# A change to a kernel

A Trainium2 kernel in raw Bass for eight cores. Each change is traced through the code before it is run; then its result is given, and at the end why.

## The inputs

From the reference program:

~~~python
kernel_name = 'mk_seq_postln_d1_jaxref_2048_8da6fa'
~~~

The reference program's inputs, by name, type and shape, before any split over the cores:

~~~text
L0_attn_x: float32 [8, 4096, 2048]
L0_attn_wq: float32 [2048, 2048]
L0_attn_wk: float32 [2048, 2048]
L0_attn_wv: float32 [2048, 2048]
L0_attn_wu: float32 [2048, 2048]
L0_attn_wo: float32 [2048, 2048]
L0_ffn_sim_matrix: float32 [2048, 16]
L0_ffn_gates: float32 [16]
L0_ffn_q_proj: float32 [16, 2048, 128]
L0_ffn_k_proj: float32 [16, 2048, 128]
L0_ffn_v_proj: float32 [16, 2048, 128]
L0_ffn_o_proj: float32 [16, 128, 2048]
~~~

## The kernel

This version passes the check below. Parts that the changes do not touch are left out, as marked.

~~~python
import contextlib
import math
import numpy as np
import ml_dtypes
import concourse.bass as bass
import concourse.mybir as mybir
from concourse.bass_utils import run_bass_kernel_spmd
F32 = mybir.dt.float32
BF16 = mybir.dt.bfloat16
AF = mybir.ActivationFunctionType
ALU = mybir.AluOpType
AX = mybir.AxisListType
L = 4096
D = 2048
NCH = 16
NH = 16
E = 16
NT = 32
ISC = 1.0 / math.sqrt(128.0)
# ... lines 20 to 22 left out
def build_program():
# ... lines 24 to 30 left out
    oproj_h = nc.dram_tensor("oprojh", [128, E, D], F32,
# ... lines 32 to 41 left out
    y32_s = nc.dram_tensor("y32_s", [D, L], F32, kind="Internal").ap()
    w3_s = nc.dram_tensor("w3_s", [80, L], BF16, kind="Internal").ap()
    identb_h = nc.inline_tensor(np.eye(128, dtype=ml_dtypes.bfloat16),
                                "c_identb").ap()
    identf_h = nc.inline_tensor(np.eye(128, dtype=np.float32),
                                "c_identf").ap()
    causal_np = np.where(np.arange(128)[:, None] >= np.arange(128)[None, :],
                         0.0, NEG).astype(ml_dtypes.bfloat16)
    causal_h = nc.inline_tensor(causal_np, "c_causal").ap()
    selg_np = np.zeros((128, E), dtype=np.float32)
    for h in range(128):
# ... lines 53 to 58 stand in the diff
        np.broadcast_to(np.array([1e-5], np.float32), (128, 1)).copy(),
        "c_cv").ap()
    sel3_np = np.zeros((80, E, 128), dtype=ml_dtypes.bfloat16)
    for h in range(E):
        for part in range(3):
            sel3_np[32 * part + h, h, :] = 1.0
    sel3_h = nc.inline_tensor(sel3_np.reshape(80, E * 128), "c_sel3").ap()
    A = contextlib.ExitStack()
    with A:
        sem = lambda n: A.enter_context(nc.semaphore(n))
        A.enter_context(nc.sbuf_tensor("fence", [128, 106000], BF16))
        top = [16512]
        def at(name, shape, dt=F32, off=None):
            size = 4 if dt == F32 else 2
            for n in shape[1:]:
                size *= n
            size = (size + 31) // 32 * 32
            if off is None:
                off = top[0]
            top[0] = off + size
            return nc.alloc_sbuf_tensor_at(name, shape, dt, offset=off)
# ... lines 80 to 82 left out
        ones128 = at("ones128", [128, 128], BF16)
        onesf = at("onesf", [128, 1])
# ... lines 85 to 92 stand in the diff
        negcs = at("negcs", [1, E])
        sigG = at("sigG", [1, E])
        sigbc = at("sigbc", [128, E])
        wrt = at("wrt", [128, NT, E])
        rt16_off = top[0]
        rt16 = at("rt16", [128, 5, 64])
        simsq = at("simsq", [128, NCH, E], off=rt16_off)
        top[0] = rt16_off + 1280
        rtc = at("rtc", [128, 12])
        rtk = at("rtk", [128, 4, 4])
        ar0_off = top[0]
        mid_off = ar0_off + 65536
        ar1_off = mid_off + 32768
        hi_off = ar1_off + 65536
# ... lines 107 to 111 left out
        arena0 = at("arena0", [128, NCH, D], BF16, off=ar0_off)
# ... lines 113 to 117 left out
        osb = at("osb", [128, 8, 512], off=hi_off)
# ... lines 119 to 123 left out
        assert top[0] <= top_off - 4096
        ou_0 = at("ou_0", [128, NCH, 512], BF16, off=mid_off)
        abuf = at("abuf", [128, 20, 512])
        xs = at("xs", [128, 4, 512])
# ... lines 128 to 135 stand in the diff
        rs1 = at("rs1", [128, 512])
        r128 = at("r128", [128, 512])
        w3r = at("w3r", [80, 512], BF16)
        wmid = at("wmid", [E, 512], BF16)
        wres = at("wres", [E, 512])
        assert top[0] <= top_off
        vtm = at("vtm", [128, NT, 128], BF16, off=mid_off)
        ybf_0 = at("ybf_0", [128, NCH, 256], BF16)
        qfm = at("qfm", [128, L], BF16)
        kfm = at("kfm", [128, L], BF16)
        qacc = at("qacc", [128, 16, 128], off=mid_off)
        ybf_1 = at("ybf_1", [128, NCH, 256], BF16, off=hi_off)
        ybf_2 = at("ybf_2", [128, NCH, 256], BF16)
# ... lines 149 to 163 stand in the diff
        waoT_1 = at("waoT_1", [128, E, 512], BF16, off=hi_off)
# ... lines 165 to 170 left out
        sel3 = at("sel3", [80, E, 128], BF16)
        assert top[0] <= top_off
        with nc.psum_tensor("p0a", [1, 16], F32) as p0a, \
                nc.psum_tensor("p0b", [128, 16], F32) as p0b, \
                nc.psum_tensor("p0c", [128, 16], F32) as p0c:
            pass
        with nc.psum_tensor("pKV", [128, 1024], F32) as pKV, \
                nc.psum_tensor("pP", [128, 3, 1024], F32) as pP:
            pass
        with nc.psum_tensor("pN", [128, 2, 512], F32) as pN, \
                nc.psum_tensor("pQU", [128, 4, 512], F32) as pQU, \
# ... lines 182 to 187 stand in the diff
                nc.psum_tensor("pW", [128, 4, 512], F32) as pW, \
                nc.psum_tensor("pS1", [128, 512], F32) as pS1, \
                nc.psum_tensor("pS2", [128, 512], F32) as pS2:
            pass
        with nc.psum_tensor("pE0", [128, 1024], F32) as pE0, \
                nc.psum_tensor("pE1", [128, 1024], F32) as pE1, \
                nc.psum_tensor("pE2", [128, 1024], F32) as pE2, \
                nc.psum_tensor("pT3", [128, 512], BF16) as pT3:
            pass
        pPE = [pE1, pE2, pE0]
        with nc.psum_tensor("pAO", [128, 512], F32) as pAO, \
                nc.psum_tensor("pL", [128, 512], F32) as pL, \
                nc.psum_tensor("pO2", [128, 2, 512], F32) as pO2, \
                nc.psum_tensor("pSS", [128, 512], F32) as pSS, \
                nc.psum_tensor("pM", [128, 512], F32) as pM, \
                nc.psum_tensor("pS", [128, 2, 512], F32) as pS:
            pass
        def load_arena(e, arena, src, done):
            for g in range(4):
                e.dma_start(arena[:, 4 * g:4 * g + 4, :],
                            fmap(src)[:, 4 * g:4 * g + 4, :]
                            ).then_inc(done, 16)
        s_const = sem("consts_loaded")
        s_p0v = sem("setup_vector_step")
        s_p0s = sem("setup_scalar_step")
# ... lines 213 to 219 stand in the diff
                    (o1x128[:], o1x128_h[:]), (constv[:], cv_h[:]),
                    (identb[:], identb_h[:]), (identf[:], identf_h[:]),
                    (causal[:], causal_h[:])]:
# ... lines 223 to 231 stand in the diff
            e.tensor_scalar(sigG[:], sigG[:], 1.0, None,
# ... lines 233 to 243 left out
            e.tensor_tensor(
                simn[:, :, 0:16], simn[:, :, 0:16],
                simbc[:].rearrange("p (o b) -> p o b", o=1)
                .broadcast_to([128, NCH, E]), ALU.mult).then_inc(s_p0v, 1)
            e.wait_ge(s_p0p, 4)
            e.tensor_scalar(negcs[:], p0a[:], -1.0 / D, None,
                            ALU.mult).then_inc(s_p0v, 1)
# ... lines 251 to 253 left out
            e.tensor_tensor(
                simn[:, :, 0:16], simn[:, :, 0:16],
                simbc[:].rearrange("p (o b) -> p o b", o=1)
# ... lines 257 to 263 stand in the diff
            e.activation(simbc[0:1, :], p0a[:], AF.Sqrt).then_inc(s_p0s, 1)
        def pe_setup(e):
            e.wait_ge(s_p0v, 2)
            for j in range(NCH):
                mm = e.matmul(p0a[:], onesf[:], simsq[:, j, :],
                              start=(j == 0), stop=(j == NCH - 1))
            mm.then_inc(s_p0p, 1)
# ... lines 271 to 276 left out
            for j in range(NCH):
                mm = e.matmul(p0a[:], onesf[:], simn[:, j, 0:16],
                              start=(j == 0), stop=(j == NCH - 1))
            mm.then_inc(s_p0p, 1)
# ... lines 281 to 321 left out
        def po_kv(e):
            def load_x(q):
# ... lines 324 to 326 left out
                for g in range(4):
                    e.dma_start(xb[:, q % 2, 4 * g:4 * g + 4, :],
# ... lines 329 to 335 stand in the diff
                            ).then_inc(s_kx[g], 16)
# ... lines 337 to 383 left out
        def pe_kv(e):
# ... lines 385 to 391 left out
            def project(kind, G, j0, j1):
# ... lines 393 to 395 left out
                for j in range(j0, j1):
                    for nn in range(2):
                        mm = e.matmul(
# ... lines 399 to 402 left out
                if j1 == NCH:
                    mm.then_inc(s_kp if kind == "K" else s_vp, 1)
            def kv(G):
# ... lines 406 to 409 left out
                for h in range(8):
                    hs = slice(h * 128, (h + 1) * 128)
                    mm = e.matmul(pKV[:, hs], ktm[:, G % 3, hs],
# ... lines 413 to 415 left out
                                  skip_group_check=True)
                mm.then_inc(s_kvmm, 1)
# ... lines 418 to 440 left out
        def ac_kv(e):
            def cast_kv(p):
                e.wait_ge(s_kvmm, 32 * p + 32)
                e.activation(
                    KVb[:, 8 * p:8 * p + 8, :].rearrange("p a b -> p (a b)"),
                    pKV[:], AF.Copy).then_inc(s_kvb, 1)
            for G in range(64):
# ... lines 448 to 452 left out
                e.activation(ktm[:, G % 3, :], pP[:, use_of["K", G] % 3, :],
                             AF.Relu, scale=ISC).then_inc(s_kev, 1)
# ... lines 455 to 473 left out
        def pe_qu(e):
# ... lines 475 to 491 left out
            for hc in range(16):
# ... lines 493 to 499 left out
                for grp in range(16):
# ... lines 501 to 516 left out
                    mm.then_inc(s_q if grp < 8 else s_u, 1)
        def ac_qu(e):
            def relu(hc, s):
# ... lines 520 to 523 left out
                e.activation(qsb[:, s % 2, :],
                             pQU[:, (16 * hc + s) % 4, :], AF.Relu,
                             scale=ISC).then_inc(s_qev, 1)
            def square(hc, s):
                x = 8 * hc + s
                e.wait_ge(s_o, x + 1)
                if x >= 2:
                    e.wait_ge(s_n, x - 1)
                e.activation(osq[:, s % 2, :], pO[:, s % 2, :],
                             AF.Square).then_inc(s_osq, 1)
            def inverse(hc, s):
                x = 8 * hc + s
                e.wait_ge(s_iv, x + 1)
                e.activation(inv[:, s % 2, :], inv[:, s % 2, :],
                             AF.Ln).then_inc(s_inv, 1)
                e.wait_ge(s_inv, 2 * x + 1)
                e.activation(inv[:, s % 2, :], inv[:, s % 2, :], AF.Exp,
                             scale=-0.5).then_inc(s_inv, 1)
# ... lines 542 to 560 left out
        def ve_qu(e):
# ... lines 562 to 567 left out
            def scale(hc, s):
                x = 8 * hc + s
                e.wait_ge(s_inv, 2 * x + 2)
                e.tensor_tensor(osb[:, s, :], pO[:, s % 2, :],
                                inv[:, s % 2, :],
                                ALU.mult).then_inc(s_vb, 1)
# ... lines 574 to 603 left out
        s_oul = [sem(f"ou_loaded{i}") for i in range(2)]
# ... lines 605 to 612 stand in the diff
        s_rt = sem("rstd_step")
# ... lines 614 to 622 left out
        s_wts = sem("w_rows_stored")
# ... lines 624 to 727 left out
            store_w(7)
# ... lines 729 to 744 stand in the diff
                            simn[:, s - 3 + g, :],
                            abuf[:, (n - 3 + g) % 20, :],
# ... lines 747 to 756 stand in the diff
                             start=True, stop=True)
                for u in range(4):
                    us = slice(u * 128, (u + 1) * 128)
                    mm = e.matmul(pX[:, u, 16:17], vb1[0:1, us],
                                  onesf[0:1, :], start=True, stop=True)
                mm.then_inc(s_tt, 1)
            def wtrans(p):
                e.wait_ge(s_vu, NVU * p + 27)
                for u in range(4):
                    mm = e.transpose(pXw[:, u * 128:(u + 1) * 128],
                                     wrt[:, 4 * p + u, :], identf[:])
                mm.then_inc(s_wtp, 1)
            e.wait_ge(s_wo, 64)
            for c in range(8):
                e.wait_ge(s_oul[c % 2], 16 * (c // 2) + 16)
                for k in range(16):
# ... lines 773 to 775 left out
                    elif n == 0:
                        e.wait_ge(s_vb, 128)
                        e.wait_ge(s_uev, 128)
                    for j in range(NCH):
                        mm = e.matmul(
                            pW[:, n % 4, :],
# ... lines 782 to 787 stand in the diff
                    if c > 0 and k == 3:
                        ltrans(c - 1)
# ... lines 790 to 819 stand in the diff
                e.activation(rs1[:], rs1[:], AF.Exp,
                             scale=-0.5).then_inc(s_rt, 1)
            def tokens(p):
                e.wait_ge(s_vu, NVU * p + 2)
                e.activation(rtk[:, 2, :], rtk[:, 0, :], AF.Ln,
                             bias=constv[:, 0:1]).then_inc(s_tk, 1)
                e.activation(rtk[:, 3, :], rtk[:, 1, :], AF.Ln,
                             scale=float(D)).then_inc(s_tk, 1)
                e.wait_ge(s_tk, 4 * p + 2)
                e.activation(rtk[:, 2, :], rtk[:, 2, :], AF.Exp,
                             scale=-0.5).then_inc(s_tk, 1)
                e.activation(rtk[:, 3, :], rtk[:, 3, :], AF.Exp,
                             scale=0.5).then_inc(s_tk, 1)
# ... lines 833 to 835 left out
                             AF.Exp).then_inc(s_ex, 1)
# ... lines 837 to 847 stand in the diff
                        elif k == 6:
                            rexp(c - 1)
            for m in range(56, 64):
                p = m % 8
                e.wait_ge(s_ln, 2 * m + 2)
                e.dma_start(
                    fmap(y32_s)[:, 2 * p:2 * p + 2, 7 * 512:8 * 512],
                    abuf[:, (2 * m) % 20:(2 * m) % 20 + 2, :]
                ).then_inc(s_yst[m // 2 % 5], 16)
        def ve_wo(e):
            def add_res(n):
# ... lines 859 to 864 left out
                e.tensor_tensor(abuf[:, n % 20, :], pW[:, n % 4, :],
                                xs[:, n % 4, :], ALU.add).then_inc(s_av, 1)
            def variance(p):
                e.wait_ge(s_lg, 4 * p + 4)
# ... lines 869 to 879 stand in the diff
                if g == 0:
                    e.wait_ge(s_rt, 2 * p + 2)
                e.tensor_tensor(
                    ab, ab, mu1[:].rearrange("p (o n) -> p o n", o=1)
                    .broadcast_to([128, 2, 512]),
                    ALU.subtract).then_inc(s_ln, 1)
                e.wait_ge(s_ln, 2 * m + 1)
                e.tensor_tensor(
                    ab, ab, rs1[:].rearrange("p (o n) -> p o n", o=1)
                    .broadcast_to([128, 2, 512]),
                    ALU.mult).then_inc(s_ln, 1)
# ... lines 891 to 900 left out
            def route(p):
                n = NVU * p + 7
                e.wait_ge(s_tk, 4 * p + 4)
                e.tensor_tensor(rtk[:, 3, :], rtk[:, 3, :], rtk[:, 2, :],
                                ALU.mult).then_inc(s_vu, 1)
# ... lines 906 to 911 left out
                e.tensor_tensor(rtk[:, 3, :], rtk[:, 3, :], rtk[:, 2, :],
                                ALU.mult).then_inc(s_vu, 1)
# ... lines 914 to 943 left out
                e.tensor_tensor(d3(4), d3(1), d3(3),
                                ALU.subtract).then_inc(s_vu, 1)
                e.wait_ge(s_vu, n + 9)
                e.tensor_tensor(d3(2), d3(4), bcc(2),
                                ALU.mult).then_inc(s_vu, 1)
# ... lines 949 to 955 left out
                e.tensor_tensor(d3(3), d3(2), d3(1),
                                ALU.mult).then_inc(s_vu, 1)
                e.tensor_scalar(d3(4), d3(1), -1.0, 1e9, ALU.add,
                                ALU.mult).then_inc(s_vu, 1)
# ... lines 960 to 962 left out
            def route2(p):
                n = NVU * p + 7
                e.wait_ge(s_ex, p + 1)
                e.reduce_sum(col(0), d3(0), axis=AX.X).then_inc(s_vu, 1)
                e.wait_ge(s_vu, n + 17)
                e.reciprocal(rtc[:, 0:4], rtc[:, 0:4]).then_inc(s_vu, 1)
                e.tensor_tensor(d3(2), d3(0), d3(1),
                                ALU.mult).then_inc(s_vu, 1)
                e.wait_ge(s_vu, n + 19)
                e.tensor_tensor(wrt[:, 4 * p:4 * p + 4, :], d3(2), bcc(0),
                                ALU.mult).then_inc(s_vu, 1)
            def w_rows(p):
# ... lines 975 to 980 left out
                e.tensor_tensor(wres[:], pXw[:], w3r[0:16, :],
                                ALU.subtract).then_inc(s_wte, 1)
# ... lines 983 to 986 left out
                e.tensor_tensor(w3r[64:80, :], wres[:], wmid[:],
                                ALU.subtract).then_inc(s_wte, 1)
            e.memset(w3r[:], 0.0)
            for c in range(8):
                for k in range(16):
# ... lines 992 to 994 left out
                    if c > 0:
# ... lines 996 to 1005 left out
                        elif k == 10:
                            w_rows(c - 1)
            add_res(127)
            variance(7)
# ... lines 1010 to 1013 left out
            for g in range(8):
                norm(7, g)
                if g % 2 == 1:
# ... lines 1017 to 1024 stand in the diff
        trans_at = {first_of[1] + 4 + 7 * k: k for k in range(8)}
        trans_at.update({first_of[2] + 4 + 7 * k: 8 + k for k in range(8)})
        def wpart(pi, hf, j, nn):
# ... lines 1028 to 1030 left out
            return (arena0 if pi == 1 else arena1)[:, j, c0:c0 + 512]
        def po_mix(e):
# ... lines 1033 to 1043 stand in the diff
        def steps_of_tile(pi, g):
# ... lines 1045 to 1051 stand in the diff
                e.wait_ge(s_av, 128)
            elif x == 2:
                e.wait_ge(s_wte, WTE * 8)
            elif x == 16:
                e.wait_ge(s_pqb, 64)
            elif x == first_of[1]:
                e.wait_ge(s_pk, 64)
            elif x == first_of[2]:
                e.wait_ge(s_pv, 64)
            if x in trans_at:
                k = trans_at[x]
                src = qtm if k < 8 else ktm2
                e.wait_ge(s_mixs,
                          steps_of_tile(k // 8, 4 * (k % 8) + 3))
                if k > 0:
                    e.wait_ge(s_t3v, k)
                for u in range(4):
                    mm = e.transpose(pT3[:, u * 128:(u + 1) * 128],
                                     src[:, 4 * (k % 8) + u, :],
                                     identb[:])
                mm.then_inc(s_t3, 1)
            e.wait_ge(s_yb[i % 3], 16 * (i // 3 + 1))
# ... lines 1074 to 1079 stand in the diff
                        ybf[i % 3][:, j,
                                   (g % 2) * 128:(g % 2 + 1) * 128],
                        wpart(pi, hf, j, nn),
                        start=(j == 0), stop=(j == NCH - 1))
            mm.then_inc(s_pe, 1)
        def pe_mix(e):
            for x in range(2, len(items)):
                mix_item(e, x)
        def mix(e, x):
# ... lines 1089 to 1093 left out
            if x in trans_at:
                k = trans_at[x]
                dstf = qfm if k < 8 else kfm
                e.wait_ge(s_t3, k + 1)
# ... lines 1098 to 1102 left out
            e.tensor_tensor(
# ... lines 1104 to 1107 left out
                .broadcast_to([128, 8, 128]),
                ALU.mult).then_inc(s_mixs, 1)
            e.wait_ge(s_mixs, n + 1)
            e.reduce_sum(
# ... lines 1112 to 1114 left out
            if hf:
                e.wait_ge(s_mixs, n + 2)
                e.tensor_tensor(accf2[:], accf2[:], part,
                                ALU.add).then_inc(s_mixs, 1)
# ... lines 1119 to 1133 stand in the diff
        s_yl = [sem(f"y_block_loaded{i}") for i in range(4)]
# ... lines 1135 to 1138 left out
        s_hi = sem("shift_row_step")
        s_sT = sem("scores_t")
        s_exp = sem("probs_t")
        s_pva = sem("pv_accumulated")
# ... lines 1143 to 1155 stand in the diff
        SLOTS = 16
        def waoT(c):
            return waoT_1 if c % 2 else waoT_0
# ... lines 1159 to 1171 left out
        def sp_out(e):
# ... lines 1173 to 1181 left out
                ).then_inc(s_yl[n % 4], 16)
# ... lines 1183 to 1188 stand in the diff
            for n in range(3):
# ... lines 1190 to 1194 left out
        def po_out(e):
# ... lines 1196 to 1202 stand in the diff
                        a2[:, (2 * m) % 20:(2 * m) % 20 + 2, :]
# ... lines 1204 to 1206 left out
        def pe_out(e):
            def wait_bank(T, k):
# ... lines 1209 to 1212 left out
                elif prev < n1:
# ... lines 1214 to 1216 left out
            def max_block(T, b):
                u, kb = b // (T + 1), b % (T + 1)
                i = 4 * T + u
                N = 512 if kb < T else (u + 1) * 128
# ... lines 1221 to 1223 left out
                mm = e.matmul(pS[:, b % 2, 0:N],
# ... lines 1225 to 1227 left out
                if kb == T:
                    mm = e.matmul(pS[:, b % 2, N - 128:N], identb[:],
                                  causal[:], start=False, stop=True)
# ... lines 1231 to 1238 stand in the diff
                                  start=True, stop=True)
                mm.then_inc(s_mt, 1)
            def st_block(T, kb):
# ... lines 1242 to 1244 left out
                if kb == 0:
                    e.wait_ge(s_hi, 2 * T + 2)
# ... lines 1247 to 1250 left out
                mm = e.matmul(dst[:, q0:512], ones128[:], m2[:, q0:512],
                              start=False, stop=(kb < 4 * T))
                if kb >= 4 * T:
                    mm = e.matmul(dst[:, q0:q0 + 128], causal[:],
                                  identb[:], start=False, stop=True)
                mm.then_inc(s_sT, 1)
# ... lines 1257 to 1270 left out
            def w_bcast(T, ei):
                if ei < 2:
                    e.wait_ge(s_exp, c0(T + 1) + ei - 1)
                else:
                    e.wait_ge(s_wa, 16 * T + ei - 1)
                if T == 0 and ei == 0:
                    e.wait_ge(s_w3, 32)
                e.matmul(pS[:, ei % 2, :], sel3[:, ei, :],
                         w3[:, T * 512:(T + 1) * 512], start=True,
                         stop=True).then_inc(s_wb, 1)
            def p2_item(T, kb):
                if kb < 4 * T + 4:
# ... lines 1283 to 1305 stand in the diff
            for T in range(9):
                n1 = 4 * (T + 1)
                for k in range(SLOTS):
# ... lines 1309 to 1319 left out
                    if T > 0:
                        c = T - 1
                        n = 16 * c + k
# ... lines 1323 to 1329 stand in the diff
                                e.wait_ge(s_wa, 16 * c + ei + 1)
                            mm = e.matmul(
                                pO2[:, n % 2, :],
                                arena0[:, ei, k * 128:(k + 1) * 128],
                                waoT(c)[:, ei, :],
                                start=(ei == 0), stop=(ei == E - 1))
                            if ei == E - 1:
                                mm.then_inc(s_o2, 1)
                        if T < 8 and k == 5 and ei == 7:
                            shift_rows(T)
                        for b, pos in zip(b_items, at_b):
                            if pos == ei:
                                max_block(T, b)
                        for kb, pos in zip(k_items, at_k):
                            if pos == ei:
                                p2_item(T, kb)
                        for wi, pos in zip(w_items, at_w):
                            if pos == ei:
# ... lines 1348 to 1355 stand in the diff
                idx = c0(T) + b
                u, kb = b // (T + 1), b % (T + 1)
                N = 512 if kb < T else (u + 1) * 128
# ... lines 1359 to 1368 left out
            def shift_rows(T):
# ... lines 1370 to 1372 left out
                e.tensor_copy(m2[0:1, :], pM[0:1, :]).then_inc(s_hi, 1)
                e.wait_ge(s_hi, 2 * T + 1)
                e.tensor_tensor(m2[32:33, :], pM[0:1, :], m2[0:1, :],
                                ALU.subtract).then_inc(s_hi, 1)
            def ao_norm(T):
                e.wait_ge(s_il, 2 * T + 2)
                e.tensor_tensor(aoN[:], pAO[:], invL[:],
                                ALU.mult).then_inc(s_an, 1)
                e.wait_ge(s_an, T + 1)
            def scale(T, ei):
                x = 16 * T + ei
                e.wait_ge(s_wb, x + 1)
                e.tensor_tensor(waoT(T)[:, ei, :], aoN[:],
                                pS[:, ei % 2, :],
                                ALU.mult).then_inc(s_wa, 1)
            def add_res(n):
                e.wait_ge(s_o2, n + 1)
                e.wait_ge(s_yl[n % 4], 16 * (n // 4 + 1))
                if n >= 20:
                    m = n // 2
# ... lines 1393 to 1414 stand in the diff
                    ALU.mult).then_inc(s_vz, 1)
            e.memset(m2[:], 0.0).then_inc(s_m2z, 1)
            for T in range(10):
                n1 = 4 * (T + 1)
                for k in range(SLOTS):
# ... lines 1420 to 1427 stand in the diff
                        block_max(T, b)
# ... lines 1429 to 1432 left out
                    if T < 8:
                        if k == 4:
                            neg_max(T)
                        elif k == 5:
                            shift_rows(T)
                        elif k >= 11:
# ... lines 1439 to 1442 left out
        def ac_out(e):
            def probs(T, kb):
# ... lines 1445 to 1449 left out
                e.activation(pt[:, idx % 6, q0:512],
                             pS[:, (n1 + kb) % 2, q0:512], AF.Exp,
                             scale=ISC).then_inc(s_exp, 1)
            def inv_sum(T):
# ... lines 1454 to 1456 left out
                e.activation(invL[:], pL[:], AF.Ln).then_inc(s_il, 1)
# ... lines 1458 to 1472 stand in the diff
                    e.wait_ge(s_ss, n - 1)
# ... lines 1474 to 1481 stand in the diff
                             scale=-0.5).then_inc(s_rs, 1)
            for T in range(10):
                n1 = 4 * (T + 1)
                for k in range(SLOTS):
                    n = 16 * (T - 1) + k
                    if 1 <= n <= 128 and T > 0:
                        square(n - 1)
                    if T >= 2 and k == 1:
                        rsqrt(T - 2)
# ... lines 1491 to 1498 stand in the diff
        @block.tensor
# ... lines 1500 to 1515 left out
        def _(e):
            ac_setup(e)
# ... lines 1518 to 1523 stand in the diff
            po_kv(e)
# ... lines 1525 to 1565 left out
~~~

## The check

Each version is built for the chip and then run in the instruction-level simulator with its race detector on. The run must end, and the outputs must be finite and agree with the reference within bounds. A version can fail by a data race, a semaphore race, a deadlock, NaN or inf, wrong values, a read of memory that it has not written, or a refusal by the build. The simulator fills memory that was never written with NaN and refuses most reads of bytes that still belong to an earlier tile. The race detector takes semaphore waits and drains, with what follows from them, as order. Queue order serves between TensorE's matmuls and transposes, except in the row-tile case below; on another engine it does not order a compute instruction's write after an earlier compute instruction's read, whatever the distance. It also counts as data races, when nothing orders them, two engines on one PSUM bank and 32-partition quadrant, reads included; two matmuls from different row tiles of one tiling mode into one bank and quadrant; and two Pool instructions in which different Q7 cores both read or both write the same 16 partitions, the cores being counted from each operand's start partition. A wait on an engine's compute instruction covers its earlier compute instructions. Most reads of SBUF or PSUM bytes last written under another tensor's name are refused, padding included.

## Change 1, to the kernel above

~~~diff
--- before.py
+++ after.py
@@ -53,6 +53,9 @@
         if h % 32 < E:
             selg_np[h, h % 32] = 1.0
     selg_h = nc.inline_tensor(selg_np, "c_selg").ap()
+    bm_np = np.zeros((128, 128), dtype=np.float32)
+    bm_np[16::32, :] = 1.0 / D
+    bm_h = nc.inline_tensor(bm_np, "c_bm").ap()
     o1x128_h = nc.inline_tensor(np.ones((1, 128), dtype=np.float32),
                                 "c_o1x128").ap()
     cv_h = nc.inline_tensor(
@@ -85,8 +88,9 @@
         o1x128 = at("o1x128", [1, 128])
         constv = at("constv", [128, 1])
         nc.const_aps.register(F32, 1e-5, constv[:, 0:1])
-        osum = at("osum", [128, E], BF16)
-        osumf = at("osumf", [128, E])
+        bm = at("bm", [128, 128])
+        osum = at("osum", [128, E])
+        omean = at("omean", [128, E])
         simn = at("simn", [128, NCH, 32])
         selg = at("selg", [128, E])
         simbc = at("simbc", [128, E])
@@ -128,8 +132,8 @@
         assert top[0] <= ar1_off + 32768
         ou_1 = at("ou_1", [128, NCH, 512], BF16, off=hi_off)
         ou = [ou_0, ou_1]
-        asq1 = at("asq1", [128, 2, 512], BF16)
-        acp = at("acp", [128, 2, 512], BF16)
+        asq1 = at("asq1", [128, 5, 512], BF16)
+        s2c = at("s2c", [128, 512])
         mu1 = at("mu1", [128, 512])
         musq1 = at("musq1", [128, 512])
         vb1 = at("vb1", [128, 512])
@@ -149,15 +153,17 @@
         ybf = [ybf_0, ybf_1, ybf_2]
         qtm = at("qtm", [128, NT, 128], BF16)
         ktm2 = at("ktm2", [128, NT, 128], BF16)
+        ostg = [at("ostg_0", [128, D], off=ar0_off + 49152),
+                at("ostg_1", [128, D], off=ar0_off + 57344),
+                at("ostg_2", [128, D], off=hi_off + 16384)]
+        top[0] = hi_off + 32768
         wstage = at("wstage", [128, 8, 128], BF16)
         accf1 = at("accf1", [128, 128])
         accf2 = at("accf2", [128, 128])
         assert top[0] <= top_off
-        mu = at("mu", [128, 512], off=mid_off + 8192)
-        rstd = at("rstd", [128, 512])
+        rstd = at("rstd", [128, 512], off=mid_off + 8192)
         aoN = at("aoN", [128, 512])
         invL = at("invL", [128, 512])
-        musq = wrt[:].rearrange("p a b -> p (a b)")
         a2 = at("a2", [128, 20, 512], off=ar1_off)
         waoT_0 = at("waoT_0", [128, E, 512], BF16)
         w3 = at("w3", [80, L], BF16)
@@ -182,6 +188,8 @@
                 nc.psum_tensor("pO", [128, 2, 512], F32) as pO:
             pass
         with nc.psum_tensor("pX", [128, 4, 32], F32) as pX:
+            pass
+        with nc.psum_tensor("pB", [128, 512], F32) as pB:
             pass
         with nc.psum_tensor("pXw", [16, 512], F32) as pXw, \
                 nc.psum_tensor("pR", [128, 512], F32) as pR, \
@@ -213,7 +221,7 @@
         s_p0p = sem("setup_tensor_step")
         def sp_setup(e):
             for dst, src in [
-                    (selg[:], selg_h[:]),
+                    (selg[:], selg_h[:]), (bm[:], bm_h[:]),
                     (simn[:, :, 0:16],
                      sim_h.rearrange("(a p) b -> p a b", p=128)),
                     (sigG[:], gates_h.rearrange("e o -> o e")),
@@ -223,9 +231,10 @@
                 e.dma_start(dst, src).then_inc(s_const, 16)
         def ve_setup(e):
             e.memset(ones128[:], 1.0)
-            e.memset(simn[:, :, 16:32], 0.0)
+            e.memset(simn[:, :, 16:17], 1.0)
+            e.memset(simn[:, :, 17:32], 0.0)
             e.memset(onesf[:], 1.0).then_inc(s_p0v, 1)
-            e.wait_ge(s_const, 128)
+            e.wait_ge(s_const, 144)
             e.tensor_tensor(simsq[:], simn[:, :, 0:16], simn[:, :, 0:16],
                             ALU.mult).then_inc(s_p0v, 1)
             e.wait_ge(s_p0s, 1)
@@ -257,7 +266,7 @@
                 .broadcast_to([128, NCH, E]), ALU.add).then_inc(s_p0v, 1)
             e.tensor_copy(sigbc[:], p0c[:]).then_inc(s_p0v, 1)
         def ac_setup(e):
-            e.wait_ge(s_const, 128)
+            e.wait_ge(s_const, 144)
             e.activation(sigG[:], sigG[:], AF.Exp,
                          scale=-1.0).then_inc(s_p0s, 1)
             e.wait_ge(s_p0p, 1)
@@ -329,7 +338,7 @@
                                 fmap(x_fm)[:, 4 * g:4 * g + 4,
                                            q * 512:(q + 1) * 512]
                                 ).then_inc(s_xa[q % 2], 16)
-            e.wait_ge(s_const, 128)
+            e.wait_ge(s_const, 144)
             for g in range(4):
                 e.dma_start(xb[:, 0, 4 * g:4 * g + 4, :],
                             fmap(x_fm)[:, 4 * g:4 * g + 4, 0:512]
@@ -605,8 +614,12 @@
         s_xp = [sem(f"xres_loaded{i}") for i in range(4)]
         s_wg = sem("wo_block")
         s_av = sem("a_added")
-        s_sq = sem("a_squared_copied")
-        s_st = sem("stats_summed")
+        s_sq = sem("a_squared")
+        s_st = sem("squares_of_four_blocks")
+        s_rc = sem("logits_and_sums_copied")
+        s_s2 = sem("square_sums_copied")
+        s_bm = sem("mean_on_all_rows")
+        s_bs = sem("mean_square_on_all_rows")
         s_lg = sem("logits_of_four_blocks")
         s_mm1 = sem("mean_step")
         s_var = sem("variance_step")
@@ -729,16 +742,18 @@
         def pe_wo(e):
             def stats(n):
                 s = n % 16
-                e.wait_ge(s_sq, 2 * n + 2)
-                if s == 0 and n > 0:
-                    e.wait_ge(s_mm1, 2 * (n // 16))
-                    e.wait_ge(s_var, 2 * (n // 16))
-                e.matmul(pS1[:], ones128[:], acp[:, n % 2, :],
-                         start=(s == 0), stop=(s == 15))
-                e.matmul(pS2[:], ones128[:], asq1[:, n % 2, :],
-                         start=(s == 0), stop=(s == 15)
-                         ).then_inc(s_st, 1)
                 if s % 4 == 3:
+                    e.wait_ge(s_sq, n + 1)
+                    if s == 3 and n > 3:
+                        e.wait_ge(s_rc, n // 16)
+                        e.wait_ge(s_s2, n // 16)
+                    for g in range(4):
+                        mm = e.matmul(
+                            pS2[32 * g:32 * g + 32, :], ones128[:, 0:32],
+                            asq1[:, (n - 3 + g) % 5, :],
+                            start=(s == 3), stop=(s == 15),
+                            skip_group_check=True)
+                    mm.then_inc(s_st, 1)
                     for g in range(4):
                         mm = e.matmul(
                             pR[32 * g:32 * g + 32, :],
@@ -747,10 +762,19 @@
                             start=(s == 3), stop=(s == 15),
                             skip_group_check=True)
                     mm.then_inc(s_lg, 1)
-            def ltrans(p):
-                e.wait_ge(s_var, 2 * p + 2)
+            def means(p):
+                e.wait_ge(s_rc, p + 1)
+                if p > 0:
+                    e.wait_ge(s_mm1, 2 * p)
+                e.matmul(pS1[:], bm[:], r128[:], start=True,
+                         stop=True).then_inc(s_bm, 1)
+                e.wait_ge(s_s2, p + 1)
                 if p > 0:
                     e.wait_ge(s_wte, WTE * p)
+                e.matmul(pB[:], bm[:], s2c[:], start=True,
+                         stop=True).then_inc(s_bs, 1)
+            def ltrans(p):
+                e.wait_ge(s_var, p + 1)
                 for u in range(4):
                     us = slice(u * 128, (u + 1) * 128)
                     e.matmul(pX[:, u, 0:16], r128[:, us], selg[:],
@@ -782,6 +806,8 @@
                             arena0[:, j, k * 128:(k + 1) * 128],
                             ou[c % 2][:, j, :],
                             start=(j == 0), stop=(j == NCH - 1))
+                        if c > 0 and k == 1 and j == 12:
+                            means(c - 1)
                     mm.then_inc(s_wg, 1)
                     if n > 0:
                         stats(n - 1)
@@ -790,30 +816,32 @@
                     if c > 0 and k == 9:
                         wtrans(c - 1)
             stats(127)
-            mix_item(e, 0)
+            mix_item(e, 0, lambda: means(7))
             ltrans(7)
             mix_item(e, 1)
             wtrans(7)
         def ac_wo(e):
-            def square_copy(n):
+            def square(n):
                 e.wait_ge(s_av, n + 1)
-                if n >= 2:
-                    e.wait_ge(s_st, n - 1)
-                e.activation(asq1[:, n % 2, :], abuf[:, n % 20, :],
+                if n >= 5:
+                    e.wait_ge(s_st, (n - 5) // 4 + 1)
+                e.activation(asq1[:, n % 5, :], abuf[:, n % 20, :],
                              AF.Square).then_inc(s_sq, 1)
-                e.activation(acp[:, n % 2, :], abuf[:, n % 20, :],
-                             AF.Copy).then_inc(s_sq, 1)
+            def square_sums(p):
+                e.wait_ge(s_st, 4 * p + 4)
+                if p > 0:
+                    e.wait_ge(s_bs, p)
+                e.activation(s2c[:], pS2[:], AF.Copy).then_inc(s_s2, 1)
             def mean(p):
-                e.wait_ge(s_st, 16 * p + 16)
+                e.wait_ge(s_bm, p + 1)
                 if p > 0:
                     e.wait_ge(s_ln, 16 * p)
-                    e.wait_ge(s_var, 2 * p)
-                e.activation(mu1[:], pS1[:], AF.Copy,
-                             scale=1.0 / D).then_inc(s_mm1, 1)
-                e.activation(musq1[:], pS1[:], AF.Square,
-                             scale=1.0 / D).then_inc(s_mm1, 1)
+                    e.wait_ge(s_var, p)
+                e.activation(mu1[:], pS1[:], AF.Copy).then_inc(s_mm1, 1)
+                e.activation(musq1[:], pS1[:],
+                             AF.Square).then_inc(s_mm1, 1)
             def rsqrt(p):
-                e.wait_ge(s_var, 2 * p + 2)
+                e.wait_ge(s_var, p + 1)
                 e.activation(rs1[:], vb1[:], AF.Ln,
                              bias=constv[:, 0:1]).then_inc(s_rt, 1)
                 e.wait_ge(s_rt, 2 * p + 1)
@@ -837,11 +865,14 @@
             for c in range(9):
                 for k in range(16):
                     n = 16 * c + k
+                    if c > 0 and k == 1:
+                        square_sums(c - 1)
                     if 1 <= n <= 128:
-                        square_copy(n - 1)
+                        square(n - 1)
                     if c > 0:
                         if k == 1:
                             mean(c - 1)
+                        elif k == 2:
                             rsqrt(c - 1)
                         elif k == 4:
                             tokens(c - 1)
@@ -869,11 +900,11 @@
                 if p > 0:
                     e.wait_ge(s_tt, p)
                     e.wait_ge(s_rt, 2 * p)
-                e.tensor_copy(r128[:], pR[:]).then_inc(s_var, 1)
+                e.tensor_copy(r128[:], pR[:]).then_inc(s_rc, 1)
                 e.wait_ge(s_mm1, 2 * p + 2)
-                e.scalar_tensor_tensor(vb1[:], pS2[:], 1.0 / D, musq1[:],
-                                       ALU.mult,
-                                       ALU.subtract).then_inc(s_var, 1)
+                e.wait_ge(s_bs, p + 1)
+                e.tensor_tensor(vb1[:], pB[:], musq1[:],
+                                ALU.subtract).then_inc(s_var, 1)
             def norm(p, g):
                 m = 8 * p + g
                 ab = abuf[:, (2 * m) % 20:(2 * m) % 20 + 2, :]
@@ -1017,8 +1048,15 @@
                     mix(e, g // 2)
         s_pk = sem("pk_loaded")
         s_pv = sem("pv_loaded")
-        s_op = sem("oproj_loaded")
-        s_os = sem("osum_step")
+        s_op = [sem(f"oproj_loaded{i}") for i in range(3)]
+        s_os = sem("omean_step")
+        s_oc = sem("oproj_centered")
+        stage_of = [h % 3 for h in range(12)] + [2] * 4
+        stage_user = [max([g for g in range(h) if stage_of[g] == stage_of[h]]
+                          + [-1]) for h in range(E)]
+        stage_count = [16 * (1 + sum(stage_of[g] == stage_of[h]
+                                     for g in range(h)))
+                       for h in range(E)]
         s_mixs = sem("mix_step")
         s_t3 = sem("qk_transposed")
         s_t3v = sem("qk_evicted")
@@ -1033,11 +1071,14 @@
             load_arena(e, arena0, pallh["pallk"], s_pk)
             e.wait_ge(s_pe, first_of[1])
             load_arena(e, arena1, pallh["pallv"], s_pv)
+        def ac_mix(e):
             e.wait_ge(s_pe, first_of[2])
-            for g4 in range(4):
-                e.dma_start(arena0[:, 4 * g4:4 * g4 + 4, :],
-                            oproj_h[:, 4 * g4:4 * g4 + 4, :]
-                            ).then_inc(s_op, 16)
+            e.wait_ge(s_t3, 8)
+            for h in range(E):
+                if h >= 3:
+                    e.wait_ge(s_oc, stage_user[h] + 1)
+                e.dma_start(ostg[stage_of[h]][:], oproj_h[:, h, :]
+                            ).then_inc(s_op[stage_of[h]], 16)
         def sp_mix(e):
             for i in range(3, len(seq)):
                 load_y(e, i)
@@ -1045,7 +1086,7 @@
             x = max(x for x, it in enumerate(items)
                     if it[1] == pi and it[2] == g)
             return steps_before[x + 1]
-        def mix_item(e, x):
+        def mix_item(e, x, between=None):
             i, pi, g, hf = items[x]
             if x == 0:
                 e.wait_ge(s_pq, 64)
@@ -1074,6 +1115,8 @@
             if x >= 3:
                 e.wait_ge(s_mixs, steps_before[x - 3] + 1)
             for j in range(NCH):
+                if j == 4 and between:
+                    between()
                 for nn in range(2):
                     mm = e.matmul(
                         pPE[x % 3][:, nn * 512:(nn + 1) * 512],
@@ -1119,15 +1162,24 @@
                 e.wait_ge(s_mixs, n + 3)
                 e.tensor_copy(dst[:, g, :], accf2[:]).then_inc(s_mixs, 1)
             if pi == 2 and hf and g >= 16:
-                if g == 16:
-                    e.wait_ge(s_op, 64)
-                e.reduce_sum(osumf[:, g - 16:g - 15], arena0[:, g - 16, :],
+                h = g - 16
+                src = ostg[stage_of[h]]
+                e.wait_ge(s_op[stage_of[h]], stage_count[h])
+                e.reduce_sum(osum[:, h:h + 1], src[:],
                              axis=AX.X).then_inc(s_os, 1)
+                e.wait_ge(s_os, 2 * h + 1)
+                e.tensor_scalar(omean[:, h:h + 1], osum[:, h:h + 1],
+                                1.0 / D, None,
+                                ALU.mult).then_inc(s_os, 1)
+                e.wait_ge(s_os, 2 * h + 2)
+                if h == 12:
+                    e.wait_ge(s_oc, 12)
+                e.tensor_scalar(arena0[:, h, :], src[:],
+                                omean[:, h:h + 1], None,
+                                ALU.subtract).then_inc(s_oc, 1)
         def ve_mix(e):
             for x in range(4, len(items)):
                 mix(e, x)
-            e.wait_ge(s_os, 16)
-            e.tensor_copy(osum[:], osumf[:]).then_inc(s_os, 1)
         s_m2z = sem("shift_rows_zeroed")
         s_w3 = sem("w_rows_loaded")
         s_wb = sem("w_broadcast")
@@ -1143,13 +1195,10 @@
         s_il = sem("inverse_sum_step")
         s_an = sem("ao_normalized")
         s_wa = sem("wao_pair_scaled")
-        s_mu = sem("out_mean_summed")
-        s_muv = sem("out_mean_evicted")
         s_o2 = sem("out_block")
         s_vq = sem("out_block_added")
         s_sq2 = sem("out_block_squared")
         s_ss = sem("out_sumsq")
-        s_vr = sem("out_variance")
         s_rs = sem("out_rstd_step")
         s_vz = sem("ln2_step")
         s_zst = [sem(f"z_stored{i}") for i in range(10)]
@@ -1183,6 +1232,7 @@
             e.wait_ge(s_wts, 128)
             e.wait_ge(s_pe, len(items))
             e.wait_ge(s_mixs, steps_before[-1])
+            e.wait_ge(s_oc, 16)
             e.dma_start(w3[:], w3_s).then_inc(s_w3, 16)
             e.dma_start(sel3[:].rearrange("p a b -> p (a b)"),
                         sel3_h[:]).then_inc(s_w3, 16)
@@ -1196,7 +1246,7 @@
             for c in range(8):
                 for p in range(8):
                     m = 8 * c + p
-                    e.wait_ge(s_vz, 2 * m + 2)
+                    e.wait_ge(s_vz, m + 1)
                     e.dma_start(
                         fmap(z_fm)[:, 2 * p:2 * p + 2,
                                    c * 512:(c + 1) * 512],
@@ -1231,8 +1281,6 @@
                 mm.then_inc(s_s1, 1)
             def shift_rows(T):
                 e.wait_ge(s_nm, T + 1)
-                if T > 1:
-                    e.wait_ge(s_muv, 2 * (T - 1))
                 for u in range(4):
                     mm = e.matmul(pM[0:1, u * 128:(u + 1) * 128],
                                   negm[:, u:u + 1], identf[:],
@@ -1283,23 +1331,10 @@
                     st_block(T, kb)
                 if kb >= 2:
                     pv_block(T, kb - 2)
-            def out_mean(c):
-                if c == 0:
-                    e.wait_ge(s_os, 17)
-                if c < 7:
-                    e.wait_ge(s_hi, 2 * c + 4)
-                elif c > 0:
-                    e.wait_ge(s_muv, 2 * c)
-                for ei in range(E):
-                    mm = e.matmul(
-                        pM[:], osum[:, ei:ei + 1].broadcast_to([128, 128]),
-                        waoT(c)[:, ei, :], start=(ei == 0),
-                        stop=(ei == E - 1))
-                mm.then_inc(s_mu, 1)
             def sumsq(n):
                 e.wait_ge(s_sq2, n + 1)
                 if n % 16 == 0 and n > 0:
-                    e.wait_ge(s_vr, n // 16)
+                    e.wait_ge(s_rs, 2 * (n // 16) - 1)
                 e.matmul(pSS[:], ones128[:], asq[:, n % 2, :],
                          start=(n % 16 == 0),
                          stop=(n % 16 == 15)).then_inc(s_ss, 1)
@@ -1323,7 +1358,7 @@
                         if n >= 2:
                             e.wait_ge(s_vq, n - 1)
                     if T == 1 and k == 0:
-                        e.wait_ge(s_op, 64)
+                        e.wait_ge(s_oc, 16)
                     for ei in range(E):
                         if T > 0:
                             if k == 0:
@@ -1348,8 +1383,6 @@
                                 w_bcast(T, wi)
                     if T > 0 and n > 0:
                         sumsq(n - 1)
-                    if T > 0 and k == 12:
-                        out_mean(c)
             sumsq(127)
         def ve_out(e):
             def block_max(T, b):
@@ -1393,22 +1426,11 @@
                     e.wait_ge(s_zst[m % 10], 16 * (m // 10))
                 e.tensor_tensor(a2[:, n % 20, :], pO2[:, n % 2, :],
                                 ys[:, n % 4, :], ALU.add).then_inc(s_vq, 1)
-            def variance(c):
-                e.wait_ge(s_ss, 16 * c + 16)
-                e.wait_ge(s_muv, 2 * c + 2)
-                e.scalar_tensor_tensor(rstd[:], pSS[:], 1.0 / D, musq,
-                                       ALU.mult,
-                                       ALU.subtract).then_inc(s_vr, 1)
             def norm(c, p):
                 m = 8 * c + p
                 ab = a2[:, (2 * m) % 20:(2 * m) % 20 + 2, :]
                 if p == 0:
                     e.wait_ge(s_rs, 2 * c + 2)
-                e.tensor_tensor(
-                    ab, ab, mu[:].rearrange("p (o n) -> p o n", o=1)
-                    .broadcast_to([128, 2, 512]),
-                    ALU.subtract).then_inc(s_vz, 1)
-                e.wait_ge(s_vz, 2 * m + 1)
                 e.tensor_tensor(
                     ab, ab, rstd[:].rearrange("p (o n) -> p o n", o=1)
                     .broadcast_to([128, 2, 512]),
@@ -1420,8 +1442,6 @@
                     n = 16 * (T - 1) + k
                     if 1 <= n <= 128 and T > 0:
                         add_res(n - 1)
-                    if T >= 2 and k == 1:
-                        variance(T - 2)
                     b_items = [b for b in range(n1)
                                if T < 8 and p1_slot(T, b) == k]
                     for b in b_items[:len(b_items) // 2]:
@@ -1458,15 +1478,6 @@
                 e.wait_ge(s_il, 2 * T + 1)
                 e.activation(invL[:], invL[:], AF.Exp,
                              scale=-1.0).then_inc(s_il, 1)
-            def mean(c):
-                e.wait_ge(s_mu, c + 1)
-                if c > 0:
-                    e.wait_ge(s_vz, 16 * c)
-                    e.wait_ge(s_vr, c)
-                e.activation(mu[:], pM[:], AF.Copy,
-                             scale=1.0 / D).then_inc(s_muv, 1)
-                e.activation(musq, pM[:], AF.Square,
-                             scale=1.0 / D).then_inc(s_muv, 1)
             def square(n):
                 e.wait_ge(s_vq, n + 1)
                 if n >= 2:
@@ -1474,8 +1485,10 @@
                 e.activation(asq[:, n % 2, :], a2[:, n % 20, :],
                              AF.Square).then_inc(s_sq2, 1)
             def rsqrt(c):
-                e.wait_ge(s_vr, c + 1)
-                e.activation(rstd[:], rstd[:], AF.Ln,
+                e.wait_ge(s_ss, 16 * c + 16)
+                if c > 0:
+                    e.wait_ge(s_vz, 8 * c)
+                e.activation(rstd[:], pSS[:], AF.Ln, scale=1.0 / D,
                              bias=constv[:, 0:1]).then_inc(s_rs, 1)
                 e.wait_ge(s_rs, 2 * c + 1)
                 e.activation(rstd[:], rstd[:], AF.Exp,
@@ -1491,8 +1504,6 @@
                     for kb in range(n1):
                         if T < 8 and p2_slot(T, kb) == k:
                             probs(T, kb)
-                    if 1 <= T <= 8 and k == 12:
-                        mean(T - 1)
                     if T < 8 and k == 11:
                         inv_sum(T)
         block = A.enter_context(nc.Block())
@@ -1518,6 +1529,7 @@
             ac_kv(e)
             ac_qu(e)
             ac_wo(e)
+            ac_mix(e)
             ac_out(e)
         @block.gpsimd
         def _(e):
~~~

### Trace

1. The diff, in order.
- `bm` constant: rows 16, 48, 80, 112 hold 1/D.
- SBUF: `bm`, fp32 `osum`, `omean`; `asq1` gets 5 slots; `acp` becomes `s2c`; `ostg_0..2` over arena0's tail and `qtm`; `mu` and `musq` go.
- PSUM: `pB` in its own block, hence bank 0 with `pX`/`pXw`.
- Setup: column 16 of `simn` is 1.0; `s_const` 144.
- First norm: sums come from `pR`/`pS2` through `means`; semaphores `s_rc`, `s_s2`, `s_bm`, `s_bs`; `s_var` counts 1 per chunk.
- Mix: oproj staged by the ACT queue, centered on Vector into arena0; `s_op` x3, `s_oc`.
- Out: mean path removed; `rsqrt` reads `pSS`; `s_vz` counts 1 per norm.

2. Setup. The list is selg, bm, simn, sigG, o1x128, constv, identb, identf, causal: 9 DMAs, 144. The printed waiters all say 144. The memsets of columns 16 and 17:32 touch nothing that the `simn` DMA (0:16) writes, and the later `onesf` increment covers them. In `pR`, row 32g+16 now holds the plain sum; `selg` is zero there, so the logits are unaffected.

3. Is the mean arithmetic right? Group g of `pR` sums blocks g, g+4, g+8, g+12. `bm.T @ r128` adds the four rows 32g+16 times 1/D on all outputs: the mean. `pS2` has every row of quadrant g holding the squares of those blocks; `bm` selects one per quadrant, giving the mean square. `tensor_tensor(vb1, pB, musq1)` has one PSUM input. Values agree with the old formula.

4. `asq1` slots: square(5) waits `s_st`>=1, whose group read slots 0..3. Square(9) reuses slot 4, `(4)//4+1`=2, whose group reads squares 4..7. Square(16) reuses slot 1 (square 11), waits 3, group 8..11. Square(127): 122//4+1=31, group 120..123, and 122 lies in it. Group k needs squares to 4k+3 only, which never wait for that group. No cycle.

5. `pS2` starts: four matmuls with `start=(s == 3)` write four different quadrants. The Trainium skill's PSUM page makes the zero region bank x quadrants, so none clears another's bits. They are column tiles of one row tile. The rewrite at n=16p+3 waits `s_s2`>=p and `s_rc`>=p.

6. Bank 0. `pB` is written after `s_wte, WTE * p`, so the previous `pXw` is read. `ltrans` waits `s_var`>=p+1, which follows Vector's read of `pB`; only then is `pX` written. `pB` is written whole (512 columns) and read under its own name.

7. `r128`, `s2c`, `pS1`, `mu1`. `r128` is overwritten after `s_tt, p`, and `ltrans` comes after `means` on TensorE, so that wait covers `means`. `s2c` waits `s_bs, p`. `pS1` waits `s_mm1, 2 * p`. `musq1` waits `s_var, p`, `mu1` waits `s_ln, 16 * p`. All closed.

8. Can the chunk boundary deadlock? For c=1: TensorE block 16, then stats(15), then block 17 with `means(0)` at j=12. It needs `s_rc`>=1 (Vector copy, after `s_lg`>=4 from stats(15)) and `s_s2`>=1 (ACT at k=1, before square(16)). ACT's square(16) needs add_res(16), needing block 16 only. Mean(0) then needs `s_bm`. `rsqrt` at k=2 follows square(17), which needs block 17, which ends after `means`. This closes if Vector's variance stands after add_res(16) and before add_res(17), and the first norm stands after add_res(17). Those Vector lines (996 to 1005) are left out; ACT's mean already stood behind square(16), so variance cannot stand earlier than k=1. The printed lines show no cycle.

9. Last chunk: `mix_item(e, 0, lambda: means(7))` runs `means` at j=4 between matmuls into `pE1`, banks 2 and 3; `pS1` is bank 6, `pB` bank 0. Vector's variance(7) copy needs only stats(127); ACT at c=8, k=1 needs `s_st`>=32, given by stats(127). Item 2 (`pE0`, banks 0 and 1) waits all `s_wte`, after every reader of `pB`.

10. Space. Constants up to `rtk`, with three unseen tensors taken as the identities and the causal block, come to about 8320 bytes. The high part in the first norm is `ou_1` 16384, `asq1` 5120, `s2c` 2048, five fp32 rows 10240, then 1024+1024+2048: 37888. With 212000 bytes of fence less 163840 and about 8320, roughly 39.8 KB remain. The exact limit `top_off` is left out; the sum fits by some 1.9 KB.

11. Staging. `ostg_0` covers arena0 rows 12 and 13, `ostg_1` rows 14 and 15, `ostg_2` exactly `qtm`. The ACT DMAs wait `s_pe, first_of[2]`, after all K-pass reads of arena0, and `s_t3, 8`, after the `qtm` transposes. h=3 waits `s_oc`>=1; h=11 waits 9 (user 8); h=12 waits 12 (user 11); h=15 waits 15. Counts: stage 2 is used by 2, 5, 8, 11, 12..15, so h=15 waits 128. One DMA per stage semaphore is in flight. Writing row 12 over `ostg_0` waits `s_oc`>=12, which covers every read of `ostg_0`/`ostg_1`. TensorE reads arena0, last written under that name, after `s_oc, 16`.

12. Vector's last subtract reads `ostg_2`; the old closing `s_os` wait is gone. Does the next `memset(m2)` hit it? The waits on 2h+1 and 2h+2 cover everything except that last subtract. The place of `m2` is in lines left out; after `waoT_1` (16384) the 8192 bytes of `ostg_2` would match a `ys` of [128, 4, 512] fp32, whose loads sit behind the new `s_oc, 16` wait. Not decided by printed lines.

13. Out phase. Centering each row of oproj makes the product's mean zero over D, and y is already normalized, so `Ln(pSS/D + eps)` is right. sumsq(16c) waits `s_rs` 2c-1, the Ln of `rsqrt(c-1)`; that Ln needs `s_ss` 16c, from sumsq(16c-1), issued earlier. `rstd` rewrite waits `s_vz` 8c. Norm's only remaining multiply follows `s_rs`, which follows square and add_res. Stores wait m+1.

14. Removed waits: `pM` rewrite by `shift_rows(T)` still waits `s_nm` T+1, issued on Vector after its previous `pM` reads. `waoT` rewrite goes through `s_wb`, behind chunk T-2's matmuls on TensorE.

15. Weighing: no printed line fails. The riskiest new access is the centered write into arena0 rows 12..15 over the staging buffers, closed by `e.wait_ge(s_oc, 12)`. The residual doubt is the hidden Vector order at the chunk boundary and the place of `m2`. The forecast is a pass.

Verdict before the run: it passes the check (chance of passing: 72 in 100).

### Result

The version failed with a data race.

~~~text
RaceCondition: Single-core race (core 0)
WRITE(wstage_106) without proper synchronization with prior op READ(w3r_91) that updates w_rows_stored to 128, but this WRITE only waited on w_rows_stored >= 112. The prior op is SDMA packets on HWDGE queue of SP (qSPDynamicHW) engines 0,1,2,3,4,5,6,7,8,9,10,11,12,13,14,15 (#307 on engine 0).
Prior Instruction I-33081 :  SP DMACopy out=[dt.bfloat16@w3_s_set+3584:[[4096, 80], [1, 512]]] in=[dt.bfloat16@w3r_91_set:[[512, 80], [1, 512]]] queue=qSPDynamicHW mode=Copy oob_is_err=True cce_op=AluOpType.bypass single_packet=False ant_dge_precooked=True  update:S[w_rows_stored]+=16
Current Instruction I-26076 : DVE TensorTensor out=[dt.bfloat16@wstage_106_set:[[1024, 128], [1, 1024]]] in=[dt.float32@pE1_set:[[1024, 128], [1, 1024]], dt.float32@wrt_59_set:[[512, 128], [1, 8], [0, 128]]] op=AluOpType.mult  update:S[mix_step]++1
~~~

## Trying a fix

The last `w3r` store on SP, which brings `w_rows_stored` to 128, may still read when Vector writes `wstage`; Vector has waited only for 112. The change grew `asq1` from 2048 to 5120 bytes, moving later rows up 3072. From `hi_off`, `r128` now covers 31744 to 33792 and `w3r` 33792 to 34816, while `wstage` covers 32768 to 34816. Before, `w3r` ended at 31744, below `wstage`. The repair must keep `w3r` off `wstage`. Allocating it before `r128` puts it at 31744 to 32768, inside `ktm2` as before and written much later; a wait for 128 would tie the first mix step to a DMA. `r128` then covers `wstage`; its last TensorE reads are in `ltrans(7)`, likely behind Vector's waits for `w_rows(7)`. `accf1` and `accf2` still meet only `wmid`.

~~~diff
--- before.py
+++ after.py
@@ -139,6 +139,6 @@
         vb1 = at("vb1", [128, 512])
         rs1 = at("rs1", [128, 512])
+        w3r = at("w3r", [80, 512], BF16)
         r128 = at("r128", [128, 512])
-        w3r = at("w3r", [80, 512], BF16)
         wmid = at("wmid", [E, 512], BF16)
         wres = at("wres", [E, 512])
~~~

`w3r` ends exactly where `wstage` begins, so no early mix write touches the bytes being stored. The space total is unchanged. `ktm2` already lay over `w3r` in the passing kernel, and later SP loads on the same rings likely give the order there. The new risk is `r128` under `wstage`, resting on left-out Vector lines, and faults in the mix or out phase that this race hid. A pass is more likely than not. Chance of passing: 76 in 100.

The patched version passed the check.

The run confirms that no race on `w3r` is left and that the sum still fits; the patched version was not run on a chip. The patch cures the fault by placement, adds no wait and gives up nothing of the change. The try guessed at left-out Vector lines for `r128` over `wstage`; the detector found no race there. The order between the last `w3r` store and the writes of `ktm2` also rests on left-out lines; the detector found no race there either. "still meet only `wmid`" holds against the failing version; before the change `accf1` and `accf2` met none of these rows.

## Why change 1 failed

The rule is in the check: waits and drains, with what follows from them, order two accesses. The Trainium skill's DMA page agrees: only the full completion count says that a DMA is done. A chip could store mix products as routing rows (not run).

In the passing kernel `wstage` lay over `wres`, which the printed lines touch only on Vector. `w3r` lay under `ktm2`, written far later on Vector; the waits for later SP loads on the same rings, which reach Vector through TensorE, are likely what ordered those bytes.

The trace in hindsight. Step 10 stopped short. It formed the sum "37888" and asked only whether it fits, which it does. Read as offsets, the same terms place `w3r`, while step 11 had "`ostg_2` exactly `qtm`", which leads to the place of `wstage`. No step laid one list over the other. That rows which had moved would meet the same later tenants was assumed. The printed `at` calls, the semaphore name "w_rows_stored" and the lone printed wait `e.wait_ge(s_wts, 128)`, far later in `sp_out`, would have raised the question.

Step 7 closed the buffers among their own users only, leaving out later tenants of the bytes. Step 15 therefore named the wrong access as the riskiest, the centered write into `arena0`, and its "no printed line fails" had never been tested against the moved offsets.

Step 12's doubt about `ostg_2` and `m2` concerns lines the repair leaves alone; the patched version passed, so the check found no fault there.

To carry over. When a buffer in a hand-placed SBUF region grows, recompute the offset of every buffer after it and lay the new spans over the later phase's tenants, looking first for a moved buffer that a DMA still reads.
